# A change to a kernel

A Trainium2 kernel in raw Bass. Each change is traced through the code before it is run; then its result is given, and at the end why.

## The inputs

From the reference program:

~~~python
kernel_name = 'mk_lm_tower_d1_tok_ids4096_r4_9bf0c8'
~~~

The reference program's inputs, by name, type and shape:

~~~text
x: int32 [4, 512]
L0_tok_A: float32 [16, 50257]
L0_tok_B: float32 [1024, 16]
L0_attn_Wqk_w: float32 [256, 1024]
L0_attn_Wqk_b: float32 [256]
L0_attn_Wv_w: float32 [128, 1024]
L0_attn_Wv_b: float32 [128]
L0_attn_Wo_w: float32 [1024, 128]
L0_attn_Wo_b: float32 [1024]
L0_ffn_gate_q: int32 [3584, 1024]
L0_ffn_gate_s: float32 [3584, 8]
L0_ffn_up_q: int32 [3584, 1024]
L0_ffn_up_s: float32 [3584, 8]
L0_ffn_down_q: int32 [1024, 3584]
L0_ffn_down_s: float32 [1024, 28]
~~~

## The kernel

This version passes the check below. Parts that the changes do not touch are left out, as marked.

~~~python
from contextlib import ExitStack
import concourse.bass as bass
from concourse import mybir
ALU = mybir.AluOpType
ACT = mybir.ActivationFunctionType
AX = mybir.AxisListType
F32 = mybir.dt.float32
F16 = mybir.dt.float16
BF16 = mybir.dt.bfloat16
I32 = mybir.dt.int32
P = 128
def lm_tower_kernel(nc, ids, A_T, B_T, wqkv_T, qkv_b, wo_T, wo_b, ffn_q, ffn_s, out):
    NT = ids.shape[1]
    R, D = B_T.shape
    HD = wo_T.shape[0]
    H = 8
    E = HD // H
    KD = D // P
    NB = 4
    TB = NT // NB
    S = TB * P
    IT = ffn_q.shape[0]
    BI = 4
    NBLK = IT // BI
    HALF = D // 2
    EPS = 1e-5
    TERMS = 6
    KS = TERMS * E
    KX = KS + 3
    XS = 1024.0
    ctx = ExitStack()
    with ctx:
        def sb(name, shape, dt):
            return ctx.enter_context(nc.sbuf_tensor(name, shape, dt))
        def sem(name):
            return ctx.enter_context(nc.semaphore(name))
        hres = sb("hres", [P, NT, D], F32)
        xT = sb("xT", [P, NB, KD, 2, S], F16)
        wts = sb("wts", [P, BI, 3, 2, D], F16)
        zT = sb("zT", [P, BI, 2, S], F16)
        qst = sb("qst", [P, 2, HALF], I32)
        sst = sb("sst", [P, 2, HALF], F32)
        tnh = sb("tnh", [P, 2, S], F32)
        zf = sb("zf", [P, 2, S], F32)
# ... lines 45 to 63 left out
        smax = sb("smax", [P, 4], F32)
        sall = sb("sall", [P, 4], F32)
        sexp = sb("sexp", [P, 8], I32)
        spow = sb("spow", [P, 8], I32)
        late = wts[:, 2:4, :, :, :].rearrange("p a b c d -> p (a b c d)")
        qT = late[:, 0:4096].bitcast(BF16).rearrange("p (h s) -> p h s", h=H)
        kT = late[:, 4096:8192].bitcast(BF16).rearrange("p (h s) -> p h s", h=H)
        BT = late[:, 8192:10240].bitcast(F32)[0:R, :]
        bo = late[:, 10240:12288].bitcast(F32)
        zflat = zT[:, :, :, :].rearrange("p a b c -> p (a b c)")
        woT = zflat[:, 0:2048].bitcast(F32)
        xs = zflat[:, 2048:4096].bitcast(F32)
        stacks = tnh[:, :, :].rearrange("p a b -> p (a b)").bitcast(BF16)
        qstack = stacks[:, 0:H * KS].rearrange("p (h r e) -> p h r e", h=H, r=TERMS)
        kstack = stacks[:, H * KS:2 * H * KS].rearrange("p (h r e) -> p h r e", h=H, r=TERMS)
        zff = zf[:, :, :].rearrange("p a b -> p (a b)")
        Mqkv = zff[:, 0:3 * HD]
        vaug = zff[:, 3 * HD:3 * HD + TB * H * (E + 1)].rearrange("p (t h e) -> p t h e", t=TB, h=H)
# ... lines 82 to 91 left out
        s_ld = hres[0:IT, NT - 3:NT, :]
        banks = ctx.enter_context(nc.psum_tensor("banks", [P, 8, 512], F32))
        def bank(i, n=1):
            return banks[:, i, :] if n == 1 else banks[:, i:i + n, :]
        def bankb(i):
            return banks[:, i, :].bitcast(BF16)
# ... lines 98 to 103 left out
        sall_in = sem("sall_in")
        low_in = sem("low_in")
# ... lines 106 to 109 left out
        spow_step = sem("spow_step")
# ... lines 111 to 160 left out
        q_in = [sem("q_in0"), sem("q_in1")]
        s_in = [sem("s_in0"), sem("s_in1")]
        w_made = sem("w_made")
        whi_made = sem("whi_made")
        wlo_made = sem("wlo_made")
        gate_ps = sem("gate_ps")
        up_ps = sem("up_ps")
        tanh_made = sem("tanh_made")
        sg_made = sem("sg_made")
        zf_made = sem("zf_made")
        gu_free = sem("gu_free")
        zhi_made = sem("zhi_made")
        zlo_made = sem("zlo_made")
        down_ps = sem("down_ps")
        down_free = sem("down_free")
        out_done = sem("out_done")
        GU_UNITS = BI * 4
        DN_UNITS = BI * 2
        UNITS = GU_UNITS + DN_UNITS
        block = ctx.enter_context(nc.Block())
        def stand(eng):
            eng.sem_inc(waited, 1)
        @block.sync
        def _(sp):
            sp.dma_start(ids_sb[:, :], ids).then_inc(ids_in, 16)
            sp.dma_start(BT, B_T).then_inc(BT_in, 16)
            sp.dma_start(wqkv, wqkv_T.rearrange("(k p) n -> p k n", p=P)).then_inc(wqkv_in, 16)
            sp.dma_start(Mqkv[R:R + 1, :], qkv_b).then_inc(bias_in, 16)
            sp.dma_start(bo, wo_b.partition_broadcast(P)).then_inc(bo_in, 16)
            sp.dma_start(woT, wo_T).then_inc(wo_in, 16)
            sp.dma_start(s_ld, ffn_s).then_inc(sall_in, 16)
            def load_unit(it, m, half, u, slot):
                if u is not None:
                    sp.wait_ge(wlo_made, u)
                sp.dma_start(qst[:, slot, :], ffn_q[it, m, :, half * HALF:(half + 1) * HALF])\
                    .then_inc(q_in[slot], 16)
                sp.dma_start(sst[:, slot, :], ffn_s[it, m, half * HALF:(half + 1) * HALF]
                             .partition_broadcast(P)).then_inc(s_in[slot], 16)
            for n in range(GU_UNITS):
                load_unit(n // 4, n // 2 % 2, n % 2, n - 1 if n >= 2 else None, n % 2)
            with sp.Fori(0, NBLK - 1) as b:
                for n in range(DN_UNITS):
                    load_unit(b * BI + n // 2, 2, n % 2, b * UNITS + GU_UNITS + n - 1, n % 2)
                for n in range(GU_UNITS):
                    load_unit(b * BI + BI + n // 4, n // 2 % 2, n % 2, b * UNITS + UNITS + n - 1, n % 2)
            for n in range(DN_UNITS):
                load_unit((NBLK - 1) * BI + n // 2, 2, n % 2, (NBLK - 1) * UNITS + GU_UNITS + n - 1, n % 2)
            for t in range(NT):
                sp.wait_ge(down_free, 2 + (NBLK - 1) * NT + t + 1)
                sp.dma_start(out[t * P:(t + 1) * P, :], hres[:, t, :]).then_inc(out_done, 16)
            sp.wait_ge(out_done, 16 * NT)
        @block.gpsimd
        def _(pool):
# ... lines 214 to 250 left out
                    def kp(j):
                        return part[:, t % 2, j, HD:2 * HD].rearrange("p (h e) -> p h e", h=H)
# ... lines 253 to 257 left out
            def split_lo(base, it, m, half, n):
                u = base + n
                pool.wait_ge(whi_made, u + 1)
                dst = wts[:, it, m, :, half * HALF:(half + 1) * HALF]
                pool.tensor_tensor(dst[:, 1, :], sst[:, n % 2, :], dst[:, 0, :], ALU.subtract)\
                    .then_inc(wlo_made, 1)
            for n in range(GU_UNITS):
                split_lo(0, n // 4, n // 2 % 2, n % 2, n)
            with pool.Fori(0, NBLK - 1) as b:
                for n in range(DN_UNITS):
                    split_lo(b * UNITS + GU_UNITS, n // 2, 2, n % 2, n)
                for n in range(GU_UNITS):
                    split_lo(b * UNITS + UNITS, n // 4, n // 2 % 2, n % 2, n)
            for n in range(DN_UNITS):
                split_lo((NBLK - 1) * UNITS + GU_UNITS, n // 2, 2, n % 2, n)
        @block.scalar
        def _(act):
# ... lines 275 to 325 left out
            def split_hi(base, it, m, half, n):
                act.wait_ge(w_made, base + n + 1)
                act.activation(wts[:, it, m, 0, half * HALF:(half + 1) * HALF], sst[:, n % 2, :], ACT.Copy)\
                    .then_inc(whi_made, 1)
            def step(n, it):
                s = n * BI + it
                act.wait_ge(gate_ps, s + 1)
                act.activation(tnh[:, it % 2, :], bank(it % 2), ACT.Tanh,
                               scale=spow[:, 3:4].bitcast(F32)).then_inc(tanh_made, 1)
                act.wait_ge(zf_made, s + 1)
                act.activation(zT[:, it, 0, :], zf[:, it % 2, :], ACT.Copy).then_inc(zhi_made, 1)
            def one_block(b, is_last):
                for c in range(NB):
                    for it in range(BI):
                        step(b * NB + c, it)
                        if c == 0:
                            if it == 0:
                                act.wait_ge(down_ps, b * NT)
                            for k in range(2):
                                split_hi(b * UNITS + GU_UNITS, it, 2, k, 2 * it + k)
                        if c == NB - 1 and not is_last:
                            for k in range(4):
                                split_hi(b * UNITS + UNITS, it, k // 2, k % 2, 4 * it + k)
            for n in range(GU_UNITS):
                split_hi(0, n // 4, n // 2 % 2, n % 2, n)
            with act.Fori(0, NBLK - 1) as b:
                one_block(b, False)
            one_block(NBLK - 1, True)
        @block.vector
        def _(dve):
            dve.wait_ge(sall_in, 16)
            dve.memset(smax[:, :], 0.0).then_inc(smax_made, 1)
            dve.wait_ge(smax_made, 1)
            dve.tensor_reduce(smax[0:IT, 0:3], s_ld, AX.X, ALU.max, apply_absolute_value=True)\
# ... lines 360 to 372 left out
            dve.tensor_scalar(sexp[:, 4:7], sexp[:, 0:3], -1, 265, ALU.mult, ALU.add).then_inc(spow_step, 1)
            dve.tensor_scalar(sexp[:, 3:4], sexp[:, 0:1], -22, None, ALU.add).then_inc(spow_step, 1)
            dve.tensor_tensor(sexp[:, 7:8], sexp[:, 0:1], sexp[:, 1:2], ALU.add).then_inc(spow_step, 1)
            dve.wait_ge(spow_step, 5)
            dve.tensor_tensor(sexp[:, 7:8], sexp[:, 7:8], sexp[:, 2:3], ALU.add).then_inc(spow_step, 1)
            dve.wait_ge(spow_step, 6)
            dve.tensor_scalar(sexp[:, 7:8], sexp[:, 7:8], -252, 1, ALU.add, ALU.max).then_inc(spow_step, 1)
            dve.wait_ge(spow_step, 7)
            dve.tensor_scalar(sexp[:, 7:8], sexp[:, 7:8], 254, None, ALU.min).then_inc(spow_step, 1)
            dve.wait_ge(spow_step, 8)
            dve.tensor_single_scalar(spow[:, 3:8], sexp[:, 3:8], 23, ALU.logical_shift_left)\
# ... lines 384 to 386 left out
            with dve.Fori(0, NB) as b:
                STEPS = 5
# ... lines 389 to 416 left out
                    def qp(j):
                        return part[:, t % 2, j, 0:HD].rearrange("p (h e) -> p h e", h=H)
# ... lines 419 to 482 left out
            dve.sem_inc(gu_free, 2)
            dve.sem_inc(down_free, 2)
            def dequant(base, m, n):
                u = base + n
                dve.wait_ge(q_in[n % 2], (u // 2) * 16 + 16 if isinstance(u, int) else base * 8 + (n // 2) * 16 + 16)
                dve.wait_ge(s_in[n % 2], (u // 2) * 16 + 16 if isinstance(u, int) else base * 8 + (n // 2) * 16 + 16)
                dve.scalar_tensor_tensor(out=sst[:, n % 2, :], in0=qst[:, n % 2, :],
                                         scalar=spow[:, 4 + m:5 + m].bitcast(F32), in1=sst[:, n % 2, :],
                                         op0=ALU.mult, op1=ALU.mult).then_inc(w_made, 1)
            def step(n, it):
                s = n * BI + it
                dve.wait_ge(tanh_made, s + 1)
                dve.scalar_tensor_tensor(out=tnh[:, it % 2, :], in0=tnh[:, it % 2, :], scalar=1.0,
                                         in1=bank(it % 2), op0=ALU.add, op1=ALU.mult).then_inc(sg_made, 1)
                dve.wait_ge(up_ps, s + 1)
                dve.wait_ge(sg_made, s + 1)
                dve.scalar_tensor_tensor(out=zf[:, it % 2, :], in0=tnh[:, it % 2, :], scalar=2.0 ** -56,
                                         in1=bank(2 + it % 2), op0=ALU.mult, op1=ALU.mult)\
                    .then_inc(zf_made, 1)
                dve.wait_ge(zf_made, s + 1)
                dve.sem_inc(gu_free, 1)
                dve.wait_ge(zhi_made, s + 1)
                dve.tensor_tensor(zT[:, it, 1, :], zf[:, it % 2, :], zT[:, it, 0, :], ALU.subtract)\
                    .then_inc(zlo_made, 1)
            def one_block(b, is_last):
                for c in range(NB):
                    n = b * NB + c
                    for it in range(BI):
                        step(n, it)
                        if c == 0:
                            for k in range(2):
                                dequant(b * UNITS + GU_UNITS, 2, 2 * it + k)
                        if c == NB - 1 and not is_last:
                            for k in range(4):
                                dequant(b * UNITS + UNITS, k // 2, 4 * it + k)
                    for t in range(TB):
                        dve.wait_ge(down_ps, n * TB + t + 1)
                        hv = hres[:, c * TB + t, :].rearrange("p (a c) -> p a c", a=2)
                        dve.scalar_tensor_tensor(out=hv, in0=bank(4 + 2 * (t % 2), 2),
                                                 scalar=spow[:, 7:8].bitcast(F32), in1=hv,
                                                 op0=ALU.mult, op1=ALU.add).then_inc(down_free, 1)
            dve.wait_ge(spow_step, 9)
            for n in range(GU_UNITS):
                dequant(0, n // 2 % 2, n)
            with dve.Fori(0, NBLK - 1) as b:
                one_block(b, False)
            one_block(NBLK - 1, True)
        @block.tensor
        def _(pe):
# ... lines 532 to 652 left out
            with pe.Fori(0, NBLK) as b:
                with pe.Fori(0, NB) as c:
                    n = b * NB + c
                    for it in range(BI):
                        s = n * BI + it
                        pe.wait_ge(wlo_made, b * UNITS + 4 * it + 4)
                        pe.wait_ge(gu_free, s + 1)
                        for m, done in ((0, gate_ps), (1, up_ps)):
                            ps = bank(2 * m + it % 2)
                            for k in range(KD):
                                w = wts[:, it, m, :, k * P:(k + 1) * P]
                                x = xT[:, c, k, :, :]
                                pe.matmul(ps, w[:, 0, :], x[:, 0, :], start=(k == 0), stop=False)
                                pe.matmul(ps, w[:, 0, :], x[:, 1, :], start=False, stop=False)
                                i = pe.matmul(ps, w[:, 1, :], x[:, 0, :], start=False, stop=(k == KD - 1))
                            i.then_inc(done, 1)
                    def down(t, k):
                        zz = zT[:, k, :, t * P:(t + 1) * P]
                        w = wts[:, k, 2, :, :]
                        for zp, wp in ((0, 0), (0, 1), (1, 0)):
                            for j in range(2):
                                i = pe.matmul(bank(4 + 2 * (t % 2) + j), zz[:, zp, :],
                                              w[:, wp, j * 512:(j + 1) * 512],
                                              start=(k == 0 and (zp, wp) == (0, 0)),
                                              stop=(k == BI - 1 and (zp, wp) == (1, 0)))
                        return i
                    pe.wait_ge(wlo_made, b * UNITS + UNITS)
                    pe.wait_ge(zlo_made, n * BI + BI - 1)
                    for t0 in range(0, TB, 2):
                        for t in (t0, t0 + 1):
                            pe.wait_ge(down_free, n * TB + t + 1)
                            for k in range(BI - 1):
                                down(t, k)
                        pe.wait_ge(zlo_made, n * BI + BI)
                        for t in (t0, t0 + 1):
                            down(t, BI - 1).then_inc(down_ps, 1)
def kernel(x, L0_tok_A, L0_tok_B, L0_attn_Wqk_w, L0_attn_Wqk_b, L0_attn_Wv_w, L0_attn_Wv_b, L0_attn_Wo_w,
           L0_attn_Wo_b, L0_ffn_gate_q, L0_ffn_gate_s, L0_ffn_up_q, L0_ffn_up_s, L0_ffn_down_q, L0_ffn_down_s):
    import numpy as np
    import concourse.bacc as bacc
    from concourse.bass_utils import run_bass_kernel_spmd
    def arr(a):
        return np.asarray(a)
    nb, seq = x.shape
    D = L0_tok_B.shape[0]
    HD = L0_attn_Wv_w.shape[0]
    wqk = arr(L0_attn_Wqk_w).reshape(HD, 2, D)
    bqk = arr(L0_attn_Wqk_b).reshape(HD, 2)
    wqkv = np.concatenate([wqk[:, 0], wqk[:, 1], arr(L0_attn_Wv_w)], 0).T
    bqkv = np.concatenate([bqk[:, 0], bqk[:, 1], arr(L0_attn_Wv_b)])[None, :]
    def up_tiles(w):
        i, d = w.shape
        return arr(w).reshape(i // P, P, d // P, P).transpose(0, 3, 2, 1).reshape(i // P, P, d)
    def up_scales(s):
        i, g = s.shape
        return arr(s).reshape(i // P, P, g).transpose(0, 2, 1).reshape(i // P, g * P)
    dq = arr(L0_ffn_down_q)
    q = np.stack([up_tiles(L0_ffn_gate_q), up_tiles(L0_ffn_up_q), dq.T.reshape(-1, P, D)], 1)
    s = np.stack([up_scales(L0_ffn_gate_s), up_scales(L0_ffn_up_s), arr(L0_ffn_down_s).T], 1)
    arrays = {
        "ids": arr(x).reshape(-1, P).T,
        "A_T": arr(L0_tok_A).T,
        "B_T": arr(L0_tok_B).T,
        "wqkv_T": wqkv,
        "qkv_b": bqkv,
        "wo_T": arr(L0_attn_Wo_w).T,
        "wo_b": arr(L0_attn_Wo_b),
        "ffn_q": q,
        "ffn_s": s,
    }
    arrays = {k: np.ascontiguousarray(v) for k, v in arrays.items()}
    nc = bacc.Bacc("TRN2", target_bir_lowering=False, num_devices=1)
    args = [nc.dram_tensor(k, v.shape, mybir.dt.from_np(v.dtype), kind="ExternalInput").ap()
            for k, v in arrays.items()]
    out = nc.dram_tensor("out", (nb * seq, D), F32, kind="ExternalOutput").ap()
    lm_tower_kernel(nc, *args, out)
    got = run_bass_kernel_spmd(nc, [arrays], core_ids=[0])
    return got.results[0]["out"].reshape(nb, seq, D)
~~~

## The check

Each version is built for the chip and then run in the instruction-level simulator with its race detector on. The run must end, and the outputs must be finite and agree with the reference within bounds. A version can fail by a data race, a semaphore race, a deadlock, NaN or inf, wrong values, a read of memory that it has not written, or a refusal by the build. The simulator fills memory that was never written with NaN and refuses most reads of bytes that still belong to an earlier tile. The race detector takes semaphore waits and drains, with what follows from them, as order. Queue order serves between TensorE's matmuls and transposes, except in the row-tile case below; on another engine it does not order a compute instruction's write after an earlier compute instruction's read, whatever the distance. It also counts as data races, when nothing orders them, two engines on one PSUM bank and 32-partition quadrant, reads included; two matmuls from different row tiles of one tiling mode into one bank and quadrant; and two Pool instructions in which different Q7 cores both read or both write the same 16 partitions, the cores being counted from each operand's start partition. A wait on an engine's compute instruction covers its earlier compute instructions. Most reads of SBUF or PSUM bytes last written under another tensor's name are refused, padding included.

## Change 1, to the kernel above

~~~diff
--- before.py
+++ after.py
@@ -9,7 +9,7 @@
 BF16 = mybir.dt.bfloat16
 I32 = mybir.dt.int32
 P = 128
-def lm_tower_kernel(nc, ids, A_T, B_T, wqkv_T, qkv_b, wo_T, wo_b, ffn_q, ffn_s, out):
+def lm_tower_kernel(nc, ids, A_T, B_T, wqkv_T, qkv_b, wo_T, wo_b, gu_q, gu_s, dn_q, dn_s, out):
     NT = ids.shape[1]
     R, D = B_T.shape
     HD = wo_T.shape[0]
@@ -19,8 +19,8 @@
     NB = 4
     TB = NT // NB
     S = TB * P
-    IT = ffn_q.shape[0]
-    BI = 4
+    IT = gu_q.shape[0]
+    BI = 2
     NBLK = IT // BI
     HALF = D // 2
     EPS = 1e-5
@@ -36,12 +36,16 @@
             return ctx.enter_context(nc.semaphore(name))
         hres = sb("hres", [P, NT, D], F32)
         xT = sb("xT", [P, NB, KD, 2, S], F16)
-        wts = sb("wts", [P, BI, 3, 2, D], F16)
-        zT = sb("zT", [P, BI, 2, S], F16)
+        wgu = sb("wgu", [P, 2, BI, 2, D], F16)
+        wdn = sb("wdn", [P, 2, BI, 2, D], F16)
+        zT = sb("zT", [P, 2, BI, 2, S], F16)
+        gsc = sb("gsc", [P, 2, BI, 2, KD], F32)
         qst = sb("qst", [P, 2, HALF], I32)
         sst = sb("sst", [P, 2, HALF], F32)
-        tnh = sb("tnh", [P, 2, S], F32)
-        zf = sb("zf", [P, 2, S], F32)
+        accd = sb("accd", [P, BI, 2, S], F32)
+        acca = sb("acca", [P, BI, 2, S], F32)
+        tmpa = sb("tmpa", [P, 2, S], F32)
+        tnh = sb("tnh", [P, S], F32)
         identf = sb("identf", [P, P], F32)
         identb = sb("identb", [P, P], BF16)
         ids_sb = sb("ids_sb", [P, NT], I32)
@@ -65,20 +69,23 @@
         sall = sb("sall", [P, 4], F32)
         sexp = sb("sexp", [P, 8], I32)
         spow = sb("spow", [P, 8], I32)
-        late = wts[:, 2:4, :, :, :].rearrange("p a b c d -> p (a b c d)")
-        qT = late[:, 0:4096].bitcast(BF16).rearrange("p (h s) -> p h s", h=H)
-        kT = late[:, 4096:8192].bitcast(BF16).rearrange("p (h s) -> p h s", h=H)
-        BT = late[:, 8192:10240].bitcast(F32)[0:R, :]
-        bo = late[:, 10240:12288].bitcast(F32)
-        zflat = zT[:, :, :, :].rearrange("p a b c -> p (a b c)")
-        woT = zflat[:, 0:2048].bitcast(F32)
-        xs = zflat[:, 2048:4096].bitcast(F32)
-        stacks = tnh[:, :, :].rearrange("p a b -> p (a b)").bitcast(BF16)
+        qT = wgu[:, 1, :, :, :].rearrange("p a b c -> p (a b c)").bitcast(BF16)\
+            .rearrange("p (h s) -> p h s", h=H)
+        kT = wdn[:, 1, :, :, :].rearrange("p a b c -> p (a b c)").bitcast(BF16)\
+            .rearrange("p (h s) -> p h s", h=H)
+        zflat = zT[:, :, :, :, :].rearrange("p q a b c -> p (q a b c)").bitcast(F32)
+        woT = zflat[:, 0:D]
+        xs = zflat[:, D:2 * D]
+        accf = accd[:, :, :, :].rearrange("p a b c -> p (a b c)")
+        BT = accf[0:R, 0:D]
+        bo = accf[:, D:2 * D]
+        accg = acca[:, :, :, :].rearrange("p a b c -> p (a b c)")
+        stacks = accg[:, 0:H * KS].bitcast(BF16)
         qstack = stacks[:, 0:H * KS].rearrange("p (h r e) -> p h r e", h=H, r=TERMS)
         kstack = stacks[:, H * KS:2 * H * KS].rearrange("p (h r e) -> p h r e", h=H, r=TERMS)
-        zff = zf[:, :, :].rearrange("p a b -> p (a b)")
-        Mqkv = zff[:, 0:3 * HD]
-        vaug = zff[:, 3 * HD:3 * HD + TB * H * (E + 1)].rearrange("p (t h e) -> p t h e", t=TB, h=H)
+        Mqkv = accg[:, 1024:1024 + 3 * HD]
+        vaug = tmpa[:, :, :].rearrange("p a b -> p (a b)")[:, 0:TB * H * (E + 1)]\
+            .rearrange("p (t h e) -> p t h e", t=TB, h=H)
         last = xT[:, NB - 1, :, :, :].rearrange("p a b c -> p (a b c)").bitcast(F32)
         probs = last.rearrange("p (n k s) -> p n k s", n=2, k=TB)
         wqkv = last[:, 0:KD * 3 * HD].rearrange("p (k n) -> p k n", k=KD)
@@ -89,7 +96,8 @@
         o_sb = last[:, 2304:2304 + TB * HD].rearrange("p (t c) -> p t c", t=TB)
         oT = last[:, 2816:2816 + S]
         BcT = last[0:R, 3072:4096]
-        s_ld = hres[0:IT, NT - 3:NT, :]
+        gs_ld = hres[:, NT - 3, 0:NBLK * BI * 2 * KD]
+        ds_ld = hres[0:IT, NT - 2, :]
         banks = ctx.enter_context(nc.psum_tensor("banks", [P, 8, 512], F32))
         def bank(i, n=1):
             return banks[:, i, :] if n == 1 else banks[:, i:i + n, :]
@@ -102,6 +110,7 @@
         wo_in = sem("wo_in")
         bo_in = sem("bo_in")
         sall_in = sem("sall_in")
+        gsc_in = [sem("gsc_in0"), sem("gsc_in1")]
         low_in = sem("low_in")
         ident_step = sem("ident_step")
         ones_set = sem("ones_set")
@@ -163,20 +172,63 @@
         w_made = sem("w_made")
         whi_made = sem("whi_made")
         wlo_made = sem("wlo_made")
-        gate_ps = sem("gate_ps")
-        up_ps = sem("up_ps")
+        gu_cast = sem("gu_cast")
+        group_ps = sem("group_ps")
+        act_evac = sem("act_evac")
+        dve_evac = sem("dve_evac")
+        pool_added = sem("pool_added")
+        merged = sem("merged")
         tanh_made = sem("tanh_made")
         sg_made = sem("sg_made")
         zf_made = sem("zf_made")
-        gu_free = sem("gu_free")
         zhi_made = sem("zhi_made")
         zlo_made = sem("zlo_made")
         down_ps = sem("down_ps")
-        down_free = sem("down_free")
+        down_added = sem("down_added")
         out_done = sem("out_done")
-        GU_UNITS = BI * 4
+        OWNER = "DADDADDADDADADAD"
+        ND, NA = OWNER.count("D"), OWNER.count("A")
+        GROUPS = []
+        for p_, o_ in enumerate(OWNER):
+            i_ = OWNER[:p_].count(o_)
+            GROUPS.append((o_, i_, i_ % 2, i_ // 2 + (0 if o_ == "D" else ND // 2)))
+        RING = 4
+        LAG = BI + 1
+        PER_BLK = NB * BI
+        BODY = 2 * PER_BLK
+        SLOTS = NBLK * PER_BLK
+        TURNS = SLOTS // BODY - 1
+        GU_UNITS = BI * 2 * 2
         DN_UNITS = BI * 2
         UNITS = GU_UNITS + DN_UNITS
+        def evac_wait(eng, s, p):
+            o, i, _, _ = GROUPS[p]
+            eng.wait_ge(dve_evac if o == "D" else act_evac, s * (ND if o == "D" else NA) + i + 1)
+        def schedule(eng, slot):
+            for s in range(LAG + 1):
+                slot(s, s, s // PER_BLK)
+            with eng.Fori(0, TURNS) as i:
+                for r in range(LAG + 1, LAG + 1 + BODY):
+                    slot(i * BODY + r, r, i * 2 + r // PER_BLK)
+            for s in range(TURNS * BODY + LAG + 1, SLOTS + LAG + 1):
+                slot(s, s, s // PER_BLK)
+        def gsc_loads(s, r, B):
+            if isinstance(s, int):
+                return 16 * (B // 2 + 1)
+            return (s - r) // BODY * 16 + 16 * (r // BODY + 1)
+        def has_groups(r):
+            return r < SLOTS
+        def has_z(r):
+            return 1 <= r <= SLOTS
+        def prefetch(r):
+            q = r % PER_BLK
+            if r >= SLOTS - PER_BLK:
+                return [], []
+            return ([2 * q, 2 * q + 1], []) if 2 * q < GU_UNITS else ([], [q - GU_UNITS // 2])
+        def gu_unit(par, k):
+            return wgu[:, par, k // 4, k // 2 % 2, (k % 2) * HALF:(k % 2 + 1) * HALF]
+        def dn_unit(par, d):
+            return wdn[:, par, d // 2, :, (d % 2) * HALF:(d % 2 + 1) * HALF]
         block = ctx.enter_context(nc.Block())
         def stand(eng):
             eng.sem_inc(waited, 1)
@@ -188,25 +240,50 @@
             sp.dma_start(Mqkv[R:R + 1, :], qkv_b).then_inc(bias_in, 16)
             sp.dma_start(bo, wo_b.partition_broadcast(P)).then_inc(bo_in, 16)
             sp.dma_start(woT, wo_T).then_inc(wo_in, 16)
-            sp.dma_start(s_ld, ffn_s).then_inc(sall_in, 16)
-            def load_unit(it, m, half, u, slot):
-                if u is not None:
-                    sp.wait_ge(wlo_made, u)
-                sp.dma_start(qst[:, slot, :], ffn_q[it, m, :, half * HALF:(half + 1) * HALF])\
-                    .then_inc(q_in[slot], 16)
-                sp.dma_start(sst[:, slot, :], ffn_s[it, m, half * HALF:(half + 1) * HALF]
-                             .partition_broadcast(P)).then_inc(s_in[slot], 16)
-            for n in range(GU_UNITS):
-                load_unit(n // 4, n // 2 % 2, n % 2, n - 1 if n >= 2 else None, n % 2)
-            with sp.Fori(0, NBLK - 1) as b:
-                for n in range(DN_UNITS):
-                    load_unit(b * BI + n // 2, 2, n % 2, b * UNITS + GU_UNITS + n - 1, n % 2)
-                for n in range(GU_UNITS):
-                    load_unit(b * BI + BI + n // 4, n // 2 % 2, n % 2, b * UNITS + UNITS + n - 1, n % 2)
-            for n in range(DN_UNITS):
-                load_unit((NBLK - 1) * BI + n // 2, 2, n % 2, (NBLK - 1) * UNITS + GU_UNITS + n - 1, n % 2)
+            sp.dma_start(gs_ld.rearrange("p (b c) -> p b c", b=NBLK), gu_s.rearrange("b p c -> p b c"))\
+                .then_inc(sall_in, 16)
+            sp.dma_start(ds_ld, dn_s).then_inc(sall_in, 16)
+            def load_block(B):
+                first = isinstance(B, int)
+                for k in range(UNITS):
+                    if not first or k >= 2:
+                        if 2 <= k < 2 + GU_UNITS:
+                            sp.wait_ge(gu_cast, B * GU_UNITS + k - 1)
+                            stand(sp)
+                        else:
+                            sp.wait_ge(w_made, B * DN_UNITS + k - 1 - (GU_UNITS if k >= 2 else 0))
+                            stand(sp)
+                    if k < GU_UNITS:
+                        src = gu_q[B * BI + k // 4, k // 2 % 2]
+                    else:
+                        d = k - GU_UNITS
+                        src = dn_q[B * BI + d // 2]
+                    sp.dma_start(qst[:, k % 2, :], src[:, (k % 2) * HALF:(k % 2 + 1) * HALF])\
+                        .then_inc(q_in[k % 2], 16)
+                    if k >= GU_UNITS:
+                        if not first or d >= 2:
+                            sp.wait_ge(wlo_made, B * DN_UNITS + d - 1)
+                            stand(sp)
+                        sp.dma_start(sst[:, d % 2, :], dn_s[B * BI + d // 2, (d % 2) * HALF:(d % 2 + 1) * HALF]
+                                     .partition_broadcast(P)).then_inc(s_in[d % 2], 16)
+            def load_scales(B, par):
+                sp.dma_start(gsc[:, par, :, :, :].rearrange("p a b c -> p (a b c)"), gu_s[B])\
+                    .then_inc(gsc_in[par], 16)
+            load_scales(0, 0)
+            load_scales(1, 1)
+            load_block(0)
+            with sp.Fori(0, NBLK // 2 - 1) as i:
+                for par in range(2):
+                    load_block(i * 2 + 1 + par)
+                    sp.wait_ge(dve_evac, (i * 2 + par + 1) * (PER_BLK * ND))
+                    stand(sp)
+                    sp.wait_ge(act_evac, (i * 2 + par + 1) * (PER_BLK * NA))
+                    stand(sp)
+                    load_scales(i * 2 + par + 2, par)
+            with sp.Fori(NBLK - 1, NBLK) as i:
+                load_block(i)
             for t in range(NT):
-                sp.wait_ge(down_free, 2 + (NBLK - 1) * NT + t + 1)
+                sp.wait_ge(down_added, 2 + (NBLK - 1) * NT + t + 1)
                 sp.dma_start(out[t * P:(t + 1) * P, :], hres[:, t, :]).then_inc(out_done, 16)
             sp.wait_ge(out_done, 16 * NT)
         @block.gpsimd
@@ -255,21 +332,40 @@
                     pool.tensor_copy(kstack[:, :, 2, :], kp(2)).then_inc(kstack_made, 1)
                 pool.wait_ge(var2_made, b + 1)
                 pool.tensor_tensor(rs2[:, :], rs2[:, :], mhalf[:, :], ALU.pow).then_inc(rstd2_made, 1)
-            def split_lo(base, it, m, half, n):
-                u = base + n
-                pool.wait_ge(whi_made, u + 1)
-                dst = wts[:, it, m, :, half * HALF:(half + 1) * HALF]
-                pool.tensor_tensor(dst[:, 1, :], sst[:, n % 2, :], dst[:, 0, :], ALU.subtract)\
+            def split_lo(B, par, d):
+                pool.wait_ge(whi_made, B * DN_UNITS + d + 1)
+                w = dn_unit(par, d)
+                pool.tensor_tensor(w[:, 1, :], sst[:, d % 2, :], w[:, 0, :], ALU.subtract)\
                     .then_inc(wlo_made, 1)
-            for n in range(GU_UNITS):
-                split_lo(0, n // 4, n // 2 % 2, n % 2, n)
-            with pool.Fori(0, NBLK - 1) as b:
-                for n in range(DN_UNITS):
-                    split_lo(b * UNITS + GU_UNITS, n // 2, 2, n % 2, n)
-                for n in range(GU_UNITS):
-                    split_lo(b * UNITS + UNITS, n // 4, n // 2 % 2, n % 2, n)
-            for n in range(DN_UNITS):
-                split_lo((NBLK - 1) * UNITS + GU_UNITS, n // 2, 2, n % 2, n)
+            def slot(s, r, B):
+                it, pit, pz = r % BI, (r - 1) % BI, (r - 1) // BI % 2
+                def add(i):
+                    m = i % 2
+                    pool.wait_ge(act_evac, s * NA + i + 1)
+                    if i >= 4:
+                        pool.wait_ge(pool_added, s * (NA - 2) + i - 3)
+                    pool.tensor_tensor(acca[:, it, m, :], acca[:, it, m, :], tmpa[:, m, :], ALU.add)\
+                        .then_inc(pool_added, 1)
+                if has_z(r):
+                    for m in range(2):
+                        pool.wait_ge(dve_evac, (s - 1) * ND + ND - 1 + m)
+                        pool.wait_ge(pool_added, (s - 1) * (NA - 2) + NA - 3 + m)
+                        pool.tensor_tensor(accd[:, pit, m, :], accd[:, pit, m, :], acca[:, pit, m, :],
+                                           ALU.add).then_inc(merged, 1)
+                if has_groups(r):
+                    for i in range(2, NA - 1):
+                        add(i)
+                if has_z(r):
+                    pool.wait_ge(zhi_made, s)
+                    pool.tensor_tensor(zT[:, pz, pit, 1, :], accd[:, pit, 1, :], zT[:, pz, pit, 0, :],
+                                       ALU.subtract).then_inc(zlo_made, 1)
+                if has_groups(r):
+                    add(NA - 1)
+                for d in prefetch(r)[1]:
+                    split_lo(B + 1, (r // PER_BLK + 1) % 2, d)
+            for d in range(DN_UNITS):
+                split_lo(0, 0, d)
+            schedule(pool, slot)
         @block.scalar
         def _(act):
             act.wait_ge(BcT_ps, 1)
@@ -323,40 +419,67 @@
                         act.activation(xT[:, b, 4 * j:4 * j + 4, 0, t * P:(t + 1) * P],
                                        bank(j).rearrange("p (k s) -> p k s", k=4), ACT.Copy)\
                             .then_inc(xhi_made, 1)
-            def split_hi(base, it, m, half, n):
-                act.wait_ge(w_made, base + n + 1)
-                act.activation(wts[:, it, m, 0, half * HALF:(half + 1) * HALF], sst[:, n % 2, :], ACT.Copy)\
-                    .then_inc(whi_made, 1)
-            def step(n, it):
-                s = n * BI + it
-                act.wait_ge(gate_ps, s + 1)
-                act.activation(tnh[:, it % 2, :], bank(it % 2), ACT.Tanh,
-                               scale=spow[:, 3:4].bitcast(F32)).then_inc(tanh_made, 1)
-                act.wait_ge(zf_made, s + 1)
-                act.activation(zT[:, it, 0, :], zf[:, it % 2, :], ACT.Copy).then_inc(zhi_made, 1)
-            def one_block(b, is_last):
-                for c in range(NB):
-                    for it in range(BI):
-                        step(b * NB + c, it)
-                        if c == 0:
-                            if it == 0:
-                                act.wait_ge(down_ps, b * NT)
-                            for k in range(2):
-                                split_hi(b * UNITS + GU_UNITS, it, 2, k, 2 * it + k)
-                        if c == NB - 1 and not is_last:
-                            for k in range(4):
-                                split_hi(b * UNITS + UNITS, it, k // 2, k % 2, 4 * it + k)
-            for n in range(GU_UNITS):
-                split_hi(0, n // 4, n // 2 % 2, n % 2, n)
-            with act.Fori(0, NBLK - 1) as b:
-                one_block(b, False)
-            one_block(NBLK - 1, True)
+            def cast_gu(B, par, k):
+                act.wait_ge(q_in[k % 2], B * (8 * UNITS) + (k // 2 + 1) * 16)
+                act.activation(gu_unit(par, k), qst[:, k % 2, :], ACT.Copy).then_inc(gu_cast, 1)
+            def split_hi(B, par, d):
+                act.wait_ge(w_made, B * DN_UNITS + d + 1)
+                act.activation(dn_unit(par, d)[:, 0, :], sst[:, d % 2, :], ACT.Copy).then_inc(whi_made, 1)
+            def slot(s, r, B):
+                it, pit, pz, par = r % BI, (r - 1) % BI, (r - 1) // BI % 2, r // PER_BLK % 2
+                for p, (o, i, m, k) in enumerate(GROUPS):
+                    if o == "D" or not has_groups(r):
+                        continue
+                    if i == 0 and r % PER_BLK == 0:
+                        act.wait_ge(gsc_in[par], gsc_loads(s, r, B))
+                    act.wait_ge(group_ps, s * (ND + NA) + p + 1)
+                    if i < 2:
+                        dst = acca[:, it, m, :]
+                        if r >= BI:
+                            act.wait_ge(merged, s * 2 - 3 + m)
+                    else:
+                        dst = tmpa[:, m, :]
+                        if r >= 1 or i >= 4:
+                            act.wait_ge(pool_added, s * (NA - 2) + i - 3)
+                    act.activation(dst, bank(p % RING), ACT.Copy, scale=gsc[:, par, it, m, k:k + 1])\
+                        .then_inc(act_evac, 1)
+                    if i == 2:
+                        tanh(s, r)
+                    if i == 4:
+                        z_hi(s, r)
+                if not has_groups(r):
+                    tanh(s, r)
+                    z_hi(s, r)
+                for k in prefetch(r)[0]:
+                    cast_gu(B + 1, 1 - par, k)
+                for d in prefetch(r)[1]:
+                    split_hi(B + 1, 1 - par, d)
+            def tanh(s, r):
+                if has_z(r):
+                    act.wait_ge(merged, s * 2 - 1)
+                    if r >= 2:
+                        act.wait_ge(zf_made, s - 1)
+                    act.activation(tnh[:, :], accd[:, (r - 1) % BI, 0, :], ACT.Tanh, scale=0.5 / XS)\
+                        .then_inc(tanh_made, 1)
+            def z_hi(s, r):
+                if has_z(r):
+                    act.wait_ge(zf_made, s)
+                    act.activation(zT[:, (r - 1) // BI % 2, (r - 1) % BI, 0, :], accd[:, (r - 1) % BI, 1, :],
+                                   ACT.Copy).then_inc(zhi_made, 1)
+            for k in range(GU_UNITS):
+                cast_gu(0, 0, k)
+            for d in range(DN_UNITS):
+                split_hi(0, 0, d)
+            schedule(act, slot)
         @block.vector
         def _(dve):
-            dve.wait_ge(sall_in, 16)
+            dve.wait_ge(sall_in, 32)
             dve.memset(smax[:, :], 0.0).then_inc(smax_made, 1)
             dve.wait_ge(smax_made, 1)
-            dve.tensor_reduce(smax[0:IT, 0:3], s_ld, AX.X, ALU.max, apply_absolute_value=True)\
+            gs_v = gs_ld.rearrange("p (t m k) -> p m t k", t=IT, m=2)
+            for m in range(2):
+                dve.tensor_reduce(smax[:, m:m + 1], gs_v[:, m], AX.XY, ALU.max, apply_absolute_value=True)
+            dve.tensor_reduce(smax[0:IT, 2:3], ds_ld, AX.X, ALU.max, apply_absolute_value=True)\
                 .then_inc(smax_made, 1)
             dve.wait_ge(BT_in, 16)
             dve.tensor_reduce(bmean[:, :], BT, AX.X, ALU.add).then_inc(Bc_step, 1)
@@ -370,17 +493,18 @@
             dve.wait_ge(spow_step, 1)
             dve.tensor_scalar(sexp[:, 0:3], sexp[:, 0:3], 64, None, ALU.max).then_inc(spow_step, 1)
             dve.wait_ge(spow_step, 2)
-            dve.tensor_scalar(sexp[:, 4:7], sexp[:, 0:3], -1, 265, ALU.mult, ALU.add).then_inc(spow_step, 1)
-            dve.tensor_scalar(sexp[:, 3:4], sexp[:, 0:1], -22, None, ALU.add).then_inc(spow_step, 1)
-            dve.tensor_tensor(sexp[:, 7:8], sexp[:, 0:1], sexp[:, 1:2], ALU.add).then_inc(spow_step, 1)
-            dve.wait_ge(spow_step, 5)
-            dve.tensor_tensor(sexp[:, 7:8], sexp[:, 7:8], sexp[:, 2:3], ALU.add).then_inc(spow_step, 1)
+            dve.tensor_scalar(sexp[:, 4:5], sexp[:, 2:3], -1, 265, ALU.mult, ALU.add).then_inc(spow_step, 1)
+            dve.tensor_tensor(sexp[:, 6:7], sexp[:, 0:1], sexp[:, 1:2], ALU.add).then_inc(spow_step, 1)
+            dve.wait_ge(spow_step, 4)
+            dve.tensor_tensor(sexp[:, 7:8], sexp[:, 6:7], sexp[:, 2:3], ALU.add).then_inc(spow_step, 1)
+            dve.tensor_scalar(sexp[:, 5:6], sexp[:, 6:7], -1, 347, ALU.mult, ALU.add).then_inc(spow_step, 1)
             dve.wait_ge(spow_step, 6)
             dve.tensor_scalar(sexp[:, 7:8], sexp[:, 7:8], -252, 1, ALU.add, ALU.max).then_inc(spow_step, 1)
-            dve.wait_ge(spow_step, 7)
+            dve.tensor_scalar(sexp[:, 5:6], sexp[:, 5:6], 1, 254, ALU.max, ALU.min).then_inc(spow_step, 1)
+            dve.wait_ge(spow_step, 8)
             dve.tensor_scalar(sexp[:, 7:8], sexp[:, 7:8], 254, None, ALU.min).then_inc(spow_step, 1)
-            dve.wait_ge(spow_step, 8)
-            dve.tensor_single_scalar(spow[:, 3:8], sexp[:, 3:8], 23, ALU.logical_shift_left)\
+            dve.wait_ge(spow_step, 9)
+            dve.tensor_single_scalar(spow[:, 4:8], sexp[:, 4:8], 23, ALU.logical_shift_left)\
                 .then_inc(spow_step, 1)
             dve.memset(kT[KS:KX, :, :], 1.0).then_inc(ones_set, 1)
             dve.wait_ge(low_in, 16 * NT)
@@ -480,53 +604,70 @@
                         xd = xT[:, b, 4 * j:4 * j + 4, :, t * P:(t + 1) * P]
                         dve.tensor_tensor(xd[:, :, 1, :], bank(j).rearrange("p (k s) -> p k s", k=4),
                                           xd[:, :, 0, :], ALU.subtract).then_inc(xlo_made, 1)
-            dve.sem_inc(gu_free, 2)
-            dve.sem_inc(down_free, 2)
-            def dequant(base, m, n):
-                u = base + n
-                dve.wait_ge(q_in[n % 2], (u // 2) * 16 + 16 if isinstance(u, int) else base * 8 + (n // 2) * 16 + 16)
-                dve.wait_ge(s_in[n % 2], (u // 2) * 16 + 16 if isinstance(u, int) else base * 8 + (n // 2) * 16 + 16)
-                dve.scalar_tensor_tensor(out=sst[:, n % 2, :], in0=qst[:, n % 2, :],
-                                         scalar=spow[:, 4 + m:5 + m].bitcast(F32), in1=sst[:, n % 2, :],
+            dve.sem_inc(down_added, 2)
+            def dequant(B, par, d):
+                dve.wait_ge(q_in[d % 2], B * (8 * UNITS) + 8 * GU_UNITS + (d // 2 + 1) * 16)
+                dve.wait_ge(s_in[d % 2], B * (8 * DN_UNITS) + (d // 2 + 1) * 16)
+                dve.scalar_tensor_tensor(out=sst[:, d % 2, :], in0=qst[:, d % 2, :],
+                                         scalar=spow[:, 4:5].bitcast(F32), in1=sst[:, d % 2, :],
                                          op0=ALU.mult, op1=ALU.mult).then_inc(w_made, 1)
-            def step(n, it):
-                s = n * BI + it
-                dve.wait_ge(tanh_made, s + 1)
-                dve.scalar_tensor_tensor(out=tnh[:, it % 2, :], in0=tnh[:, it % 2, :], scalar=1.0,
-                                         in1=bank(it % 2), op0=ALU.add, op1=ALU.mult).then_inc(sg_made, 1)
-                dve.wait_ge(up_ps, s + 1)
-                dve.wait_ge(sg_made, s + 1)
-                dve.scalar_tensor_tensor(out=zf[:, it % 2, :], in0=tnh[:, it % 2, :], scalar=2.0 ** -56,
-                                         in1=bank(2 + it % 2), op0=ALU.mult, op1=ALU.mult)\
-                    .then_inc(zf_made, 1)
-                dve.wait_ge(zf_made, s + 1)
-                dve.sem_inc(gu_free, 1)
-                dve.wait_ge(zhi_made, s + 1)
-                dve.tensor_tensor(zT[:, it, 1, :], zf[:, it % 2, :], zT[:, it, 0, :], ALU.subtract)\
-                    .then_inc(zlo_made, 1)
-            def one_block(b, is_last):
-                for c in range(NB):
-                    n = b * NB + c
-                    for it in range(BI):
-                        step(n, it)
-                        if c == 0:
-                            for k in range(2):
-                                dequant(b * UNITS + GU_UNITS, 2, 2 * it + k)
-                        if c == NB - 1 and not is_last:
-                            for k in range(4):
-                                dequant(b * UNITS + UNITS, k // 2, 4 * it + k)
-                    for t in range(TB):
-                        dve.wait_ge(down_ps, n * TB + t + 1)
-                        hv = hres[:, c * TB + t, :].rearrange("p (a c) -> p a c", a=2)
-                        dve.scalar_tensor_tensor(out=hv, in0=bank(4 + 2 * (t % 2), 2),
-                                                 scalar=spow[:, 7:8].bitcast(F32), in1=hv,
-                                                 op0=ALU.mult, op1=ALU.add).then_inc(down_free, 1)
-            dve.wait_ge(spow_step, 9)
-            for n in range(GU_UNITS):
-                dequant(0, n // 2 % 2, n)
-            with dve.Fori(0, NBLK - 1) as b:
-                one_block(b, False)
-            one_block(NBLK - 1, True)
+            def down_add(count, r):
+                t = (r - LAG) // BI % NB * TB + (r - LAG) % BI * 2
+                hv = hres[:, t + 1 if count[1] else t, :].rearrange("p (a c) -> p a c", a=2)
+                dve.wait_ge(down_ps, count[0])
+                dve.scalar_tensor_tensor(out=hv, in0=bank(4 + 2 * count[1], 2), scalar=spow[:, 7:8].bitcast(F32),
+                                         in1=hv, op0=ALU.mult, op1=ALU.add).then_inc(down_added, 1)
+            def slot(s, r, B):
+                it, pit, par = r % BI, (r - 1) % BI, r // PER_BLK % 2
+                def second_tile():
+                    if LAG + 1 <= r <= SLOTS + LAG:
+                        down_add(((s - LAG) * 2, 1), r - 1)
+                def first_tile():
+                    if LAG <= r < SLOTS + LAG:
+                        down_add(((s - LAG) * 2 + 1, 0), r)
+                def z():
+                    if has_z(r):
+                        dve.wait_ge(tanh_made, s)
+                        dve.scalar_tensor_tensor(out=tnh[:, :], in0=tnh[:, :], scalar=1.0,
+                                                 in1=accd[:, pit, 0, :], op0=ALU.add, op1=ALU.mult)\
+                            .then_inc(sg_made, 1)
+                        dve.wait_ge(sg_made, s)
+                        dve.wait_ge(merged, s * 2)
+                        dve.scalar_tensor_tensor(out=accd[:, pit, 1, :], in0=tnh[:, :],
+                                                 scalar=spow[:, 5:6].bitcast(F32), in1=accd[:, pit, 1, :],
+                                                 op0=ALU.mult, op1=ALU.mult).then_inc(zf_made, 1)
+                if not has_groups(r):
+                    second_tile()
+                    z()
+                    first_tile()
+                    return
+                for p, (o, i, m, k) in enumerate(GROUPS):
+                    if o == "A":
+                        continue
+                    if i == 0 and r % PER_BLK == 0:
+                        dve.wait_ge(gsc_in[par], gsc_loads(s, r, B))
+                    acc, sc = accd[:, it, m, :], gsc[:, par, it, m, k:k + 1]
+                    dve.wait_ge(group_ps, s * (ND + NA) + p + 1)
+                    if i < 2:
+                        if r >= BI:
+                            dve.wait_ge(zlo_made, s - 1)
+                        dve.tensor_scalar(acc, bank(p % RING), sc, None, ALU.mult).then_inc(dve_evac, 1)
+                    else:
+                        dve.wait_ge(dve_evac, s * ND + i - 1)
+                        dve.scalar_tensor_tensor(out=acc, in0=bank(p % RING), scalar=sc, in1=acc,
+                                                 op0=ALU.mult, op1=ALU.add).then_inc(dve_evac, 1)
+                    if i == 1:
+                        second_tile()
+                    if i == 5:
+                        z()
+                    if i == 7:
+                        first_tile()
+                for d in prefetch(r)[1]:
+                    dequant(B + 1, 1 - par, d)
+            dve.wait_ge(spow_step, 10)
+            for d in range(DN_UNITS):
+                dequant(0, 0, d)
+            schedule(dve, slot)
         @block.tensor
         def _(pe):
             pe.wait_ge(ident_step, 4)
@@ -650,42 +791,46 @@
                                              xs[:, (4 * j + k) * P:(4 * j + k + 1) * P], identf[:, :])
                         i.then_inc(xsT_ps, 1)
             pe.wait_ge(xlo_made, NT * 2)
-            with pe.Fori(0, NBLK) as b:
-                with pe.Fori(0, NB) as c:
-                    n = b * NB + c
-                    for it in range(BI):
-                        s = n * BI + it
-                        pe.wait_ge(wlo_made, b * UNITS + 4 * it + 4)
-                        pe.wait_ge(gu_free, s + 1)
-                        for m, done in ((0, gate_ps), (1, up_ps)):
-                            ps = bank(2 * m + it % 2)
-                            for k in range(KD):
-                                w = wts[:, it, m, :, k * P:(k + 1) * P]
-                                x = xT[:, c, k, :, :]
-                                pe.matmul(ps, w[:, 0, :], x[:, 0, :], start=(k == 0), stop=False)
-                                pe.matmul(ps, w[:, 0, :], x[:, 1, :], start=False, stop=False)
-                                i = pe.matmul(ps, w[:, 1, :], x[:, 0, :], start=False, stop=(k == KD - 1))
-                            i.then_inc(done, 1)
-                    def down(t, k):
-                        zz = zT[:, k, :, t * P:(t + 1) * P]
-                        w = wts[:, k, 2, :, :]
-                        for zp, wp in ((0, 0), (0, 1), (1, 0)):
-                            for j in range(2):
-                                i = pe.matmul(bank(4 + 2 * (t % 2) + j), zz[:, zp, :],
-                                              w[:, wp, j * 512:(j + 1) * 512],
-                                              start=(k == 0 and (zp, wp) == (0, 0)),
-                                              stop=(k == BI - 1 and (zp, wp) == (1, 0)))
-                        return i
-                    pe.wait_ge(wlo_made, b * UNITS + UNITS)
-                    pe.wait_ge(zlo_made, n * BI + BI - 1)
-                    for t0 in range(0, TB, 2):
-                        for t in (t0, t0 + 1):
-                            pe.wait_ge(down_free, n * TB + t + 1)
-                            for k in range(BI - 1):
-                                down(t, k)
-                        pe.wait_ge(zlo_made, n * BI + BI)
-                        for t in (t0, t0 + 1):
-                            down(t, BI - 1).then_inc(down_ps, 1)
+            def slot(s, r, B):
+                it, c, par = r % BI, r // BI % NB, r // PER_BLK % 2
+                downs = []
+                if LAG <= r < SLOTS + LAG:
+                    dr = r - LAG
+                    zpar, dpar, t0 = dr // BI % 2, dr // PER_BLK % 2, dr % BI * 2
+                    downs = [(t, k, zp, wp, j) for t in range(2) for k in range(BI)
+                             for zp, wp in ((0, 0), (0, 1), (1, 0)) for j in range(2)]
+                    if dr % PER_BLK == 0:
+                        pe.wait_ge(wlo_made, B * DN_UNITS + DN_UNITS)
+                    if dr % BI == 0:
+                        pe.wait_ge(zlo_made, s - 1)
+                half = len(downs) // 2
+                def down(x):
+                    t, k, zp, wp, j = downs[x]
+                    if x % half == 0:
+                        pe.wait_ge(down_added, (s - LAG) * 2 + t + 1)
+                    i = pe.matmul(bank(4 + 2 * t + j), zT[:, zpar, k, zp, (t0 + t) * P:(t0 + t + 1) * P],
+                                  wdn[:, dpar, k, wp, j * 512:(j + 1) * 512],
+                                  start=(k == 0 and (zp, wp) == (0, 0)),
+                                  stop=(k == BI - 1 and (zp, wp) == (1, 0)))
+                    if x % half == half - 1:
+                        i.then_inc(down_ps, 1)
+                for p, (o, _, m, k) in enumerate(GROUPS):
+                    n = len(GROUPS)
+                    for x in range(len(downs) * p // n, len(downs) * (p + 1) // n):
+                        down(x)
+                    if not has_groups(r):
+                        continue
+                    if p == 0 and r % PER_BLK < BI:
+                        pe.wait_ge(gu_cast, B * GU_UNITS + (it + 1) * 4)
+                    if p >= RING:
+                        evac_wait(pe, s, p - RING)
+                    elif r >= 1:
+                        evac_wait(pe, s - 1, n + p - RING)
+                    w = wgu[:, par, it, m, k * P:(k + 1) * P]
+                    pe.matmul(bank(p % RING), w, xT[:, c, k, 0, :], start=True, stop=False)
+                    pe.matmul(bank(p % RING), w, xT[:, c, k, 1, :], start=False, stop=True)\
+                        .then_inc(group_ps, 1)
+            schedule(pe, slot)
 def kernel(x, L0_tok_A, L0_tok_B, L0_attn_Wqk_w, L0_attn_Wqk_b, L0_attn_Wv_w, L0_attn_Wv_b, L0_attn_Wo_w,
            L0_attn_Wo_b, L0_ffn_gate_q, L0_ffn_gate_s, L0_ffn_up_q, L0_ffn_up_s, L0_ffn_down_q, L0_ffn_down_s):
     import numpy as np
@@ -705,10 +850,8 @@
         return arr(w).reshape(i // P, P, d // P, P).transpose(0, 3, 2, 1).reshape(i // P, P, d)
     def up_scales(s):
         i, g = s.shape
-        return arr(s).reshape(i // P, P, g).transpose(0, 2, 1).reshape(i // P, g * P)
-    dq = arr(L0_ffn_down_q)
-    q = np.stack([up_tiles(L0_ffn_gate_q), up_tiles(L0_ffn_up_q), dq.T.reshape(-1, P, D)], 1)
-    s = np.stack([up_scales(L0_ffn_gate_s), up_scales(L0_ffn_up_s), arr(L0_ffn_down_s).T], 1)
+        return arr(s).reshape(i // (2 * P), 2, P, g).transpose(0, 2, 1, 3)
+    gu_s = np.stack([up_scales(L0_ffn_gate_s), up_scales(L0_ffn_up_s)], 3)
     arrays = {
         "ids": arr(x).reshape(-1, P).T,
         "A_T": arr(L0_tok_A).T,
@@ -717,8 +860,10 @@
         "qkv_b": bqkv,
         "wo_T": arr(L0_attn_Wo_w).T,
         "wo_b": arr(L0_attn_Wo_b),
-        "ffn_q": q,
-        "ffn_s": s,
+        "gu_q": np.stack([up_tiles(L0_ffn_gate_q), up_tiles(L0_ffn_up_q)], 1),
+        "gu_s": gu_s.reshape(gu_s.shape[0], P, -1),
+        "dn_q": arr(L0_ffn_down_q).T.reshape(-1, P, D),
+        "dn_s": arr(L0_ffn_down_s).T,
     }
     arrays = {k: np.ascontiguousarray(v) for k, v in arrays.items()}
     nc = bacc.Bacc("TRN2", target_bir_lowering=False, num_devices=1)
~~~

### Trace

1. The hunks, in order.
- Signature: `ffn_q/ffn_s` become `gu_q, gu_s, dn_q, dn_s`, and `BI = 2`.
- Buffers: `wts`, `zf` give way to `wgu`, `wdn`, `gsc`, `accd`, `acca`, `tmpa`; `zT` gets a parity; `tnh` is single.
- Attention views move onto `wgu[1]`, `wdn[1]`, `zT`, `accd`, `acca`, `tmpa`. Scale scratch becomes `gs_ld`, `ds_ld`.
- Semaphores: `gsc_in`, `gu_cast`, `group_ps`, `act_evac`, `dve_evac`, `pool_added`, `merged`, `down_added`. `schedule` runs slots.
- SP: staged loads. Pool: partial sums, merge, `zT` low half. ACT: casts, evacuation, tanh, high half. DVE: scales, evacuation, z, down adds. PE: groups in banks 0-3, downs in 4-7.
- Host: new layouts.

2. Sizes. The views give D=1024, KD=8, TB=4, S=512, NT=16, HD=128, E=16. Old buffers took 49152+8192+4096+4096 = 65536 bytes per partition. New ones take 16384+16384+8192+256+8192+8192+4096+2048 = 63744. Space shrinks.

3. Do the views overlap? `stacks` uses acca floats 0:768 and `Mqkv` 1024:1408, of 2048. `vaug` uses 544 of 1024. `BT` and `bo` split `accd`. `qT` and `kT` each fill 4096 halfwords. First FFN writes to `acca`, `accd`, `tmpa` follow `group_ps`, which PE raises after `pe.wait_ge(xlo_made, NT * 2)`. The prologue writes only parity 0 of `wgu`/`wdn`, which has no alias. Disjoint in space or time.

4. Slot arithmetic. PER_BLK=8, BODY=16, LAG=3. Slots 0..3 are unrolled, the loop has r=4..19, and the tail ends at SLOTS+3. The old BI=4 divided IT, so NBLK is even. Every residue used (2, 4, 8, 16) divides 16, so r stands for s. Slot r=19 gives B=2i+2, parity 0, correct.

5. Groups. OWNER has ND=10, NA=6. D groups cover k 0..4 and A groups k 5..7, each for m 0 and 1. All 16 pairs appear once.

6. Ring banks. Group p writes `bank(p % RING)`; `evac_wait(pe, s, p - RING)` waits for the reader of the same bank, and the first four wait on s-1's p=12..15. No other engine reads that bank then, so no collision.

7. DVE accumulation. i=2 waits `s * ND + i - 1` = 10s+1, hence i=0, the same m. Same-engine read after write is covered; the Trainium skill's VectorE page says queue order alone would not be. Reuse at i<2 waits `zlo_made` ≥ s-1: slot s-2's z is the (s-1)th. That chain includes tanh, both z operations and the pool read.

8. ACT and Pool sums. i=2 of slot s waits `pool_added` ≥ 4s-1, slot s-1's i=4, the last reader of `tmpa[0]`. i=3 waits 4s; i=4 waits 4s+1. Pool `add(4)` waits its own `add(2)`. ACT writes `acca` for slot s after `merged` ≥ 2s-3+m, slot s-2's merge. The merge waits `dve_evac` 10(s-1)+9+m and `pool_added` 4(s-1)+3+m, the final terms of each m. Pool touches only SBUF.

9. z. tanh waits `merged` ≥ 2s-1 and `zf_made` ≥ s-1, protecting single `tnh`. DVE waits `tanh_made` s, then `sg_made` s and `merged` 2s. ACT waits `zf_made` s; Pool waits `zhi_made` s. Could `zT` be overwritten under downs? Chunk c is read in slots 2c+3, 2c+4; same parity is rewritten from slot 2c+5. There `second_tile()` waits `down_ps` ≥ 2(s-3) before `z()`, covering slot 2c+4, so `zf_made` carries the order.

10. Downs. At slot 3 PE waits `zlo_made` ≥ 2 and `wlo_made` ≥ 4: both chunk members and all four units. Tile t waits `down_added` ≥ 2(s-3)+t+1; with the initial 2 this is the previous use of those two banks. DVE counts are 2(s-3)+1 for the first tile and 2(s-3) for the delayed second, correct through slot SLOTS+3. Each block makes 16 adds in tile order, matching the store waits.

11. Deadlock? Tile 0 completes at PE p=7 (x=11); DVE asks for it after D i=7, p=11, while PE at p=7 needs only group 3 evacuated. Tile 1 restarts at p=8 and needs `second_tile`, run after p=2. DVE z after p=8 needs tanh, issued after ACT p=7. ACT high half follows p=12 and needs z only. Pool's `add(5)` follows the low half; ACT's p=14 follows the high half. No cycle.

12. Staging counts. UNITS=12, so each `q_in` gains 96 per block: `8 * UNITS`. Down adds 64. Each `s_in` gains 32. Load k=10 waits w_made 4B+1; k=0 of a later block waits 4B-1, unit d=2 of the previous one; `sst` waits wlo 4B+d-1. Hence one DMA at a time per slot and semaphore.

13. Weight reuse. `cast_gu(B + 1)` in slots q=0..3 follows ACT's `group_ps` wait in block B, after block B-1's matmuls. Down unit d is written at slot 8B+4+d, after ACT waited on PE work later than slot 8B+2, the last down of B-1. SP order: loading B+2 needs evacuations of block B and `w_made` of B+1's prefetch, both earlier. `load_scales` waits both evac counts, and `gsc_in` expects 16(B//2+1). All close.

14. Scale preparation. `sall_in` 32 needs both DMAs. The three reduces write separate `smax` columns, with the last increment covering earlier DVE work. The cross-partition lines are left out. `spow_step` runs 3,4 / 5,6 / 7,8 / 9 / 10, and each dependent read waits. `spow` columns 4:8 are all written.

15. Values. Previously z carried XS² times 2^(138-e0+138-e1-56) = 2^(240-e0-e1). Now it is 2^(20+347-127-e0-e1), the same, so column 7 still inverts it. With e≥64, 347-e0-e1 ≤ 219, unclamped above. tanh uses 0.5/XS because `accd` holds XS times gate. The old scaling already put q times 2^12 in fp16, so q is small and exact in the new cast. Host scales are (block, partition, it, m, k), matching `gsc`, with groups of 128 columns along k.

16. Legality. `ACT.Copy` with a [P,1] `scale` fits the skill's ScalarE form func(scale·in+bias). `tensor_scalar` and `scalar_tensor_tensor` take one PSUM tensor each. Whether the builder takes `(s - r) // BODY` on a loop expression cannot be settled here, and it leaves some doubt.

17. No fault found. The riskiest access is ACT rewriting `zT` under PE's lagged downs, closed by `dve.wait_ge(down_ps, count[0])` ahead of `zf_made`. The forecast is a pass.

Verdict before the run: it passes the check (chance of passing: 80 in 100).

### Result

The version failed with a data race.

~~~text
RaceCondition: Single-core race (core 0)
WRITE(qst) without proper synchronization with prior op READ(qst) which is DVE instruction #1769, but this WRITE is only synchronized with DVE instructions through #1768. The current op is SDMA packets on HWDGE queue of SP (qSPDynamicHW) engines 0,1,2,3,4,5,6,7,8,9,10,11,12,13,14,15 (#231 on engine 0).
Prior Instruction I-5204 : DVE TensorScalarPtr wait:S[s_in1]>=R[DVE_tmp_5113] out=[dt.float32@sst_set+512:[[1024, 128], [1, 512]]] in=[dt.int32@qst_set+512:[[1024, 128], [1, 512]], dt.float32@spow_set+4:[[8, 128], [1, 1]], dt.float32@sst_set+512:[[1024, 128], [1, 512]]] op0=AluOpType.mult reverse0=False op1=AluOpType.mult reverse1=False apply_transpose=False is_tensor_scalar_addr=False is_scalar_tensor_tensor=True is_tensor_tensor_scan=False negate_second_output=False  update:S[w_made]++1
Current Instruction I-433 :  SP DMACopy out=[dt.int32@qst_set+512:[[1024, 128], [1, 512]]] in=[dt.int32@gu_q_set+6816256:[[1024, 128], [1, 512]]] queue=qSPDynamicHW mode=Copy oob_is_err=True cce_op=AluOpType.bypass single_packet=False ant_dge_precooked=True  update:S[q_in1]+=16
~~~

## Trying a fix

The message sets an SP write of `qst` slot 1 against a DVE `dequant` read. Offset 6816256 = 26·262144 + 512, so the load is block 13, k=1, which on a 14-block reading is the last block. Its wait should be `w_made` ≥ 52, which counts block 12's d=3, the last reader. SP is instead ordered only through DVE #1768. That fits the earlier `dve_evac` wait for 12 blocks: slot 95's last evacuation comes just before the d=3 `dequant`, #1769. So the `w_made` wait is absent. The likely reason is that the one-trip `sp.Fori(NBLK - 1, NBLK)` yields a plain int, so `first = isinstance(B, int)` is true and the waits for k<2 are skipped. The `wlo_made` waits for d<2 go too. Step 12 took them as present. A repair must mark only block 0 as first, whatever B's type; an explicit argument mends both conditions.

~~~diff
--- before.py
+++ after.py
@@ -244,6 +244,5 @@
                 .then_inc(sall_in, 16)
             sp.dma_start(ds_ld, dn_s).then_inc(sall_in, 16)
-            def load_block(B):
-                first = isinstance(B, int)
+            def load_block(B, first=False):
                 for k in range(UNITS):
                     if not first or k >= 2:
@@ -272,5 +271,5 @@
             load_scales(0, 0)
             load_scales(1, 1)
-            load_block(0)
+            load_block(0, True)
             with sp.Fori(0, NBLK // 2 - 1) as i:
                 for par in range(2):
~~~

Block 13 now waits for `w_made` 51 and 52 before its first two `qst` loads and for `wlo_made` 51 and 52 before its first two `sst` loads. All four counts are reached by block 12's prefetch in slots 92 to 95, which does not depend on block 13, so no deadlock follows. Block 0 keeps its skipped waits. No space changes. The tail slots 100 to 115 may not have been checked yet; their counts close on paper, so a hidden second fault is the remaining risk. Chance of passing: 86 in 100.

The patched version passed the check.

The pass bears out the cause. The patch alters the program only where `load_block` gets a plain int other than block 0, so such a call existed; `sp.Fori(NBLK - 1, NBLK)` is the evident one. It cures the fault and takes back only the early load of k=1: SP's wait for `dve_evac` of 12 blocks already covers block 12's d=2 `dequant` in slot 94, so the restored wait of k=0 was implied. The restored `wlo_made` waits were not tested alone and appear already implied. `gsc_loads` also tests a type, but needs no mending. The patched version was not run on a chip.

## Why change 1 failed

A wait may be skipped only where no earlier access of the buffer needs it or another wait or a drain already orders that access; the type of the value that carries the block's number says nothing about that. Before the change, `load_unit` took the exemption as an argument: only the first two prologue loads passed None, and every later load waited for `wlo_made`. A chip would be exposed too: the Trainium skill says engines order only through semaphores, so the DMA may replace `qst` before DVE reads it. How often is not run.

The trace in hindsight. Step 12 went wrong: "k=0 of a later block waits 4B-1 ... Hence one DMA at a time per slot and semaphore." It assumed that `first` is true only for block 0. Step 4 ran the trips of `schedule`, but no step visited `with sp.Fori(NBLK - 1, NBLK) as i:`.

The printed code does not say what `Fori` hands out there, but asking "what if it is an int?" and recounting gives the race before any run. The same flag also drops the `wlo_made` waits for d=0 and 1 in that block, contrary to step 12; there `gu_cast` ≥ 111, reached through ACT's `pool_added` waits in slots 97 to 99, appears to cover the `sst` readers.

Step 13 repeats the slip with "loading B+2 needs evacuations of block B and `w_made` of B+1's prefetch": in the failing version the last block's loads k=0 and k=1 take no `w_made` wait. The patched version makes that sentence hold. Step 16 doubted loop expressions, but at `gsc_loads`, not here.

To carry over. Where a wait is dropped by the type of a loop index, as with `isinstance(B, int)` standing for "first block", recount every call, one-trip loops included, as if the index were an int. Then check whether any earlier read or write of the buffer is left that the remaining waits do not cover.
